# A change to a kernel

A Trainium2 kernel in raw Bass. Each change is traced through the code before it is run; then its result is given, and at the end why.

## The inputs

The reference program's inputs, by name, type and shape:

~~~text
x: float32 [3125, 256]
src: int32 [50000]
dst: int32 [50000]
L0_gnn_W: float32 [256, 256]
L0_gnn_bias: float32 [256]
L0_gnn_gamma: float32 [256]
L0_gnn_beta: float32 [256]
L0_ffn_router_w1: float32 [256, 128]
L0_ffn_router_b1: float32 [128]
L0_ffn_router_w2: float32 [128, 6]
L0_ffn_router_b2: float32 [6]
L0_ffn_expert_w1: float32 [6, 256, 256]
L0_ffn_expert_b1: float32 [6, 256]
L0_ffn_expert_w2: float32 [6, 256, 256]
L0_ffn_expert_b2: float32 [6, 256]
L0_ffn_expert_w3: float32 [6, 256, 256]
L0_ffn_expert_b3: float32 [6, 256]
~~~

## The kernel

This version passes the check below. Parts that the changes do not touch are left out, as marked.

~~~python
import concourse.bass as bass
from concourse import mybir
from contextlib import ExitStack
fp32 = mybir.dt.float32
fp16 = mybir.dt.float16
f32r = mybir.dt.float32r
i32 = mybir.dt.int32
ALU = mybir.AluOpType
ACT = mybir.ActivationFunctionType
AX = mybir.AxisListType
N, D, E = 3125, 256, 50000
P = 128
NT = -(-N // P)
FULL = N // P
LAST = N - FULL * P
DH = D // P
EP, EC = 125, 400
WIN = 16
KCH = 3
CAP = KCH * P
CNT = NT * WIN
GW = 32
GN = GW * WIN
NG = N // GN
TAILW = -(-(N - NG * GN) // WIN)
TAILN = TAILW * WIN
NPAD = NG * GN + TAILN
BK = 8
NS = GW // BK
OHR = 4
HR = 20
HLO = 64
HHI = NT * P // HLO
NEXP, H, RH = 6, 256, 128
UN = 512
UT = UN // P
UMAX = (2 * N - NEXP) // UN + NEXP
UMIN = -(-2 * N // UN)
SC = UMAX * UT
MB = 10
FW = D + NEXP
NRAW = 2 * NEXP + 6
EPS = 1e-5
XSCALE = 256.0
def build(nc, x, src, dst, W, bias, gamma, beta, rw1, rb1, rw2, rb2, w1, b1, w2, b2, w3, b3, out):
    ctx, ctx1, ctx2 = ExitStack(), ExitStack(), ExitStack()
    with ctx:
        def sb(name, shape, dt, scope=ctx):
            return scope.enter_context(nc.sbuf_tensor(name, shape, dt))
        def ps(name, shape, scope=ctx, dt=fp32):
            return scope.enter_context(nc.psum_tensor(name, shape, dt))
        def sem(name):
            return ctx.enter_context(nc.semaphore(name))
        keys_d = nc.dram_tensor("keys_d", [(E + CAP) * 2], fp32, kind="Internal").ap()
        xs_d = nc.dram_tensor("xs_d", [NT * P, D], fp32, kind="Internal").ap()
# ... lines 56 to 67 left out
        C = sb("C", [P, 2, NT, GN], fp16, ctx1)
# ... lines 69 to 79 left out
        iota_h = sb("iota_h", [P, CNT], fp16, ctx1)
# ... lines 81 to 87 left out
        ones = sb("ones", [P, P], fp32, ctx1)
        srci = sb("srci", [EP, EC], i32, ctx1)
        dsti = sb("dsti", [EP, EC], i32, ctx1)
        nexti = sb("nexti", [EP, EC], i32, ctx1)
        ti = sb("ti", [EP, 4, EC], i32, ctx1)
        dstlo = sb("dstlo", [EP, EC], fp16, ctx1)
        dsthi = sb("dsthi", [EP, EC], fp16, ctx1)
        pack = sb("pack", [EP, EC, 2], fp32, ctx1)
        padk = sb("padk", [P, 6], fp32, ctx1)
        desc = sb("desc", [EP, EC], fp32, ctx1)
        descs = sb("descs", [EP, 1], fp32, ctx1)
        mv = sb("mv", [P, NT, 2], fp32, ctx1)
        st6 = sb("st6", [P, NT, 6], fp32, ctx1)
        rstd = sb("rstd", [P, NT], fp32, ctx1)
        deg = sb("deg", [P, NT], fp32, ctx1)
        dinv = sb("dinv", [P, NT], fp32, ctx1)
        dinvs = sb("dinvs", [P, NT], fp32, ctx1)
        total = sb("total", [NT, 1], fp32, ctx1)
        rowf = sb("rowf", [1, NT * 8], fp32, ctx1)
        over = sb("over", [1, NT * 8 - 1], fp32, ctx1)
        overs = sb("overs", [1, 1], fp32, ctx1)
        row = sb("row", [1, NT * 8], i32, ctx1)
        flag = sb("flag", [1, 1], i32, ctx1)
        degr = sb("degr", [P, NT], fp32, ctx1)
        dinvz = sb("dinvz", [P, NT], fp32, ctx1)
        dstf = sb("dstf", [EP, EC], fp32, ctx1)
        goff_i = sb("goff_i", [P, NG + 1], i32, ctx1)
        gkey = sb("gkey", [EP, 1], fp32, ctx1)
        gidx = sb("gidx", [EP, 1], i32, ctx1)
        diag4 = C[:, 1, :, :].rearrange("p a b -> p (a b)").bitcast(fp32)[:, 0:(NG + 1) * GN].rearrange("p (g n) -> p g n", n=GN)
        gen_oh = C[0:EP, 0, :, :].rearrange("p a b -> p (a b)").bitcast(fp32)[:, 0:GN]
        gen_xs = C[:, 1, :, :].rearrange("p a b -> p (a b)").bitcast(fp32)
        gen_rows = ubuf[0:EP, 0, 0:D]
        hist = C[0:EP, 0, :, :].rearrange("p a b -> p (a b)")
        hist_lo = hist[:, 0:2 * HR * HLO].rearrange("p (s r n) -> p s r n", s=2, n=HLO)
        hist_hi = hist[:, 2 * HR * HLO:2 * HR * (HLO + HHI)].rearrange("p (s r n) -> p s r n", s=2, n=HHI)
        psC = [ps(f"psC{i}", [P, 512], ctx1) for i in range(4)]
        psZ = [ps(f"psZ{i}", [P, 512], ctx1) for i in range(2)]
        psY = [ps(f"psY{i}", [P, 512], ctx1) for i in range(2)]
        s_dst, s_edge, s_x, s_wt, s_cst = sem("dst_loaded"), sem("edges_loaded"), sem("x_loaded"), sem("weights_loaded"), sem("constants_ready")
        s_dve = sem("dve_step")
        s_packed, s_keys = sem("keys_packed"), sem("keys_in_dram")
        s_hoh, s_hmm = sem("degree_onehots_ready"), sem("degree_chunks_done")
        s_deg, s_cum, s_pref, s_flagmm = sem("deg_ready"), sem("cum_done"), sem("prefix_done"), sem("flag_done")
        s_cumsb, s_row, s_over = sem("totals_in_sbuf"), sem("window_starts_ready"), sem("full_windows_counted")
        s_flag = sem("flag_ready")
        s_var, s_std, s_rstd, s_xn, s_sqd = sem("var_ready"), sem("std_ready"), sem("rstd_ready"), sem("xn_ready"), sem("sqrt_deg_ready")
        s_pool = sem("pool_step")
        s_dinv, s_xhi, s_xs = sem("dinv_ready"), sem("xs_hi_ready"), sem("xs_ready")
        s_diag, s_dbmm, s_dinvb = sem("diag_ready"), sem("dinv_row_done"), sem("dinv_row_ready")
        s_turn = sem("key_loads_turn")
        s_ek = [sem(f"edge_keys_loaded{i}") for i in range(NS)]
        s_wk = sem("window_keys_ready")
        s_oh, s_cnt, s_cev = sem("onehots_ready"), sem("counts_done"), sem("counts_evicted")
        s_z, s_zev, s_y, s_yev, s_agg = sem("z_done"), sem("z_evicted"), sem("y_done"), sem("y_evicted"), sem("agg_ready")
        s_stat = sem("stats_ready")
        g_zero, g_xst, g_xsd = sem("gen_z_zeroed"), sem("gen_xs_staged"), sem("gen_xs_in_dram")
        g_row, g_oh, g_mm, g_add, g_y, g_u, g_idx, g_idx2 = (sem("gen_rows_gathered"), sem("gen_onehot_ready"), sem("gen_product_done"),
                                              sem("gen_z_added"), sem("gen_y_done"), sem("gen_u_ready"), sem("gen_index_ready"), sem("gen_key_ready"))
        g_turn = sem("gen_turn")
        windows = NG * GW + TAILW
        def parity(g):
            return g % 2 if isinstance(g, int) else bass.ds(g % 2, 1)
        def agg_at(g, m, cols):
            return agg[:, bass.ds(GN * g + m * NPAD, cols)]
        block = ctx1.enter_context(nc.Block())
        @block.sync
        def _(sp):
            sp.dma_start(dsti[:], dst.rearrange("(p c) -> p c", p=EP)).then_inc(s_dst, 16)
            sp.dma_start(srci[:], src.rearrange("(p c) -> p c", p=EP)).then_inc(s_edge, 16)
            sp.dma_start(nexti[0:EP - 1, :], dst[1:1 + (EP - 1) * EC].rearrange("(p c) -> p c", p=EP - 1)).then_inc(s_edge, 16)
            sp.dma_start(nexti[EP - 1:EP, 0:EC - 1], dst[1 + (EP - 1) * EC:E].rearrange("(p c) -> p c", p=1)).then_inc(s_edge, 16)
            sp.dma_start(nexti[EP - 1:EP, EC - 1:EC], dst[E - 1:E].rearrange("(p c) -> p c", p=1)).then_inc(s_edge, 16)
            sp.dma_start(wgcn[:], W.rearrange("(k p) n -> p k n", p=P)).then_inc(s_wt, 16)
            with nc.allow_non_contiguous_dma(reason="bias, one value per partition"):
                sp.dma_start(biasT[:], bias.rearrange("(k p) -> p k", p=P)).then_inc(s_wt, 16)
            sp.wait_ge(s_packed, 2)
            sp.dma_start(keys_d[0:2 * E].rearrange("(p c) -> p c", p=EP), pack[:].rearrange("p c k -> p (c k)")).then_inc(s_keys, 16)
            sp.dma_start(keys_d[2 * E:2 * (E + CAP)].rearrange("(p c) -> p c", p=P), padk[:]).then_inc(s_keys, 16)
            sp.wait_ge(s_keys, 32)
            sp.wait_ge(s_row, 1)
            def load_keys(first, count, slot):
                for w in range(count):
                    at = sp.value_load(row[0:1, bass.ds(first + w, 1)], min_val=0, max_val=2 * E)
                    sp.dma_start(ekeys[:, slot, w, :, :].rearrange("p k c -> p (k c)"),
                                 keys_d[bass.ds(at, 2 * CAP)].rearrange("(p c) -> p c", p=P)).then_inc(s_ek[slot], 16)
            for slot in range(NS):
                load_keys(BK * slot, BK, slot)
            with sp.Fori(1, NG) as g:
                for slot in range(NS):
                    sp.wait_ge(s_oh, GW * (g - 1) + BK * (slot + 1))
                    sp.sem_inc(s_turn, 1)
                    load_keys(GW * g + BK * slot, BK, slot)
            sp.wait_ge(s_oh, GW * (NG - 1) + BK)
            load_keys(GW * NG, TAILW, 0)
            with nc.allow_non_contiguous_dma(reason="one value per partition"):
                sp.dma_start(gammaT[:], gamma.rearrange("(k p) -> p k", p=P)).then_inc(t_gb, 16)
                sp.dma_start(betaT[:], beta.rearrange("(k p) -> p k", p=P)).then_inc(t_gb, 16)
                sp.dma_start(rb1T[:], rb1.rearrange("(k p) -> p k", p=P)).then_inc(t_w, 16)
                sp.dma_start(rw1s[:], rw1.rearrange("(k p) n -> p k n", p=P)).then_inc(t_w, 16)
                sp.dma_start(rw2s[:], rw2).then_inc(t_w, 16)
                sp.dma_start(rb2b[:], rb2.rearrange("(o n) -> o n", o=1).to_broadcast([P, NEXP])).then_inc(t_w, 16)
                for layer, b in enumerate((b1, b2)):
                    for m in range(DH):
                        sp.dma_start(b12T[:, :, layer, m], b[:, P * m:P * m + P].rearrange("e p -> p e")).then_inc(t_raw, 16)
            sp.dma_start(b3b[:].rearrange("p e d -> p (e d)"), b3.rearrange("(o e) d -> o (e d)", o=1).to_broadcast([P, NEXP * D])).then_inc(t_raw, 16)
        @block.gpsimd
        def _(gp):
            nc.gpsimd.iota(iota_i[:], pattern=[[1, GN]], base=0, channel_multiplier=0)
            nc.gpsimd.iota(diff_i[:], pattern=[[1, P]], base=0, channel_multiplier=-1)
            nc.gpsimd.iota(mask_i[:], pattern=[[WIN, 8]], base=0, channel_multiplier=-1)
            nc.gpsimd.iota(goff_i[:], pattern=[[-GN, NG + 1]], base=0, channel_multiplier=0)
            nc.gpsimd.iota(win_i[:], pattern=[[CNT, windows]], base=0, channel_multiplier=0).then_inc(s_cst, 1)
            for t in range(NT):
                gp.wait_ge(s_pool, t + 1)
                nc.gpsimd.tensor_tensor(xx[:, t, :], xx[:, t, :], xn[:, t, :], ALU.add).then_inc(s_xn, 1)
            gp.wait_ge(s_flag, 1)
            general = gp.value_load(flag[0:1, 0:1], min_val=0, max_val=2 * E)
            with gp.If(general > 0):
                gp.wait_ge(g_xst, 1)
                gp.dma_start(xs_d.rearrange("(t p) d -> p t d", p=P), gen_xs[:, :].rearrange("p (t d) -> p t d", t=NT)).then_inc(g_xsd, 16)
                gp.wait_ge(g_xsd, 16)
                with gp.Fori(0, NG + 1) as g:
                    with gp.Fori(0, EC) as c:
                        gp.wait_ge(g_add, (EC + 1) * g + c + 1)
                        nc.gpsimd.tensor_copy(gidx[:], srci[:, bass.ds(c, 1)]).then_inc(g_idx, 1)
                        gp.wait_ge(g_idx, EC * g + c + 1)
                        gp.sem_inc(g_turn, 1)
                        gp.indirect_dma_start(out=gen_rows, out_offset=None, in_=xs_d[:, :],
                                              in_offset=bass.IndirectOffsetOnAxis(ap=gidx[:, 0:1], axis=0)).then_inc(g_row, 16)
        @block.scalar
        def _(act):
            act.dma_start(xx[:, 0:FULL, :], x[0:FULL * P, :].rearrange("(t p) d -> p t d", p=P)).then_inc(s_x, 16)
            act.wait_ge(s_cst, 2)
            act.dma_start(xx[0:LAST, FULL, :], x[FULL * P:N, :]).then_inc(s_x, 16)
            act.wait_ge(s_var, 1)
            nc.scalar.activation(rstd[:], mv[:, :, 1], ACT.Sqrt, bias=eps1[:]).then_inc(s_std, 1)
            act.wait_ge(s_rstd, 1)
            for t in range(NT):
                nc.scalar.activation(xn[:, t, :], xx[:, t, :], ACT.Identity, bias=nmr[:, t:t + 1], scale=rstd[:, t:t + 1]).then_inc(s_pool, 1)
            act.wait_ge(s_deg, 1)
            nc.scalar.activation(dinv[:], deg[:], ACT.Sqrt).then_inc(s_sqd, 1)
            for g in range(NG + 1):
                act.wait_ge(s_dbmm, g + 1)
                cols = GN if g < NG else P
                nc.scalar.activation(dinvb[:, GN * g:GN * g + cols], psZ[g % 2][:, 0:cols], ACT.Copy).then_inc(s_dinvb, 1)
            def evict_z(g, h, cols):
                act.wait_ge(s_z, 2 * g + h + 1)
                nc.scalar.activation(zbuf[:, h, 0:cols], psZ[h][:, 0:cols], ACT.Copy).then_inc(s_zev, 1)
            def add_bias(g, cols):
                for m in range(DH):
                    act.wait_ge(s_yev, 2 * g + m + 1)
                    at = agg_at(g, m, cols)
                    nc.scalar.activation(at, ubuf[:, m, 0:cols], ACT.Identity, bias=biasT[:, m:m + 1]).then_inc(s_agg, 1)
            def step(g, wins, sums, lagged, cols, zcols=GN):
                for w in range(wins):
                    act.wait_ge(s_cnt, GW * g + w + 1)
                    nc.scalar.activation(C[:, parity(g), :, WIN * w:WIN * w + WIN],
                                         psC[w % 4][:, 0:CNT].rearrange("p (s n) -> p s n", s=NT), ACT.Copy).then_inc(s_cev, 1)
                    if isinstance(g, int) and g == 0 and w < NT:
                        if w == 0:
                            act.wait_ge(s_dinv, 1)
                            act.wait_ge(s_pool, NT)
                        nc.scalar.activation(xs[:, 0, w, :], xn[:, w, :], ACT.Copy, scale=dinvs[:, w:w + 1]).then_inc(s_xhi, 1)
                    if w == 12 and lagged:
                        add_bias(g - 2, GN)
                    if sums and w == 17:
                        if lagged:
                            act.wait_ge(s_y, 2 * (g - 1))
                        evict_z(g - 1, 0, zcols)
                    if lagged and w == 1:
                        evict_z(g - 2, 1, GN)
                if wins < GW:
                    add_bias(g - 2, GN)
                    act.wait_ge(s_y, 2 * (g - 1))
                    evict_z(g - 1, 0, zcols)
                    evict_z(g - 1, 1, zcols)
            step(0, GW, False, False, GN)
            step(1, GW, True, False, GN)
            act.wait_ge(s_xs, NT)
            act.wait_ge(s_xn, NT)
            with act.Fori(2, NG) as g:
                step(g, GW, True, True, GN)
            step(NG, TAILW, True, True, GN)
            step(NG + 1, 0, True, True, GN, TAILN)
            add_bias(NG, TAILN)
        @block.vector
        def _(dve):
            chain = [0]
            def link(ins):
                chain[0] += 1
                ins.then_inc(s_dve, 1)
                dve.wait_ge(s_dve, chain[0])
            nc.vector.memset(eps1[:], EPS)
            nc.vector.memset(ones[:], 1.0)
            nc.vector.memset(padk[:], -float(CNT * (windows + 1)))
            nc.vector.memset(xx[:, FULL, :], 0.0).then_inc(s_cst, 1)
            dve.wait_ge(s_cst, 2)
            nc.vector.tensor_copy(iota_h[:], iota_i[:, 0:CNT])
            nc.vector.tensor_copy(win_off[:], win_i[:])
            nc.vector.tensor_scalar(ident16[:], diff_i[:], 0.0, None, ALU.is_equal)
            nc.vector.tensor_scalar(identf[:], diff_i[:], 0.0, None, ALU.is_equal)
            nc.vector.tensor_scalar(below[:], mask_i[:], 0.0, None, ALU.is_gt)
            nc.vector.tensor_scalar(upper[:], diff_i[0:NT, 0:NT], 0.0, None, ALU.is_gt)
            dve.wait_ge(s_dst, 16)
            nc.vector.tensor_scalar(ti[:, 0, :], dsti[:], HLO - 1, None, ALU.bitwise_and)
            link(nc.vector.tensor_scalar(ti[:, 1, :], dsti[:], 6, None, ALU.logical_shift_right))
            nc.vector.tensor_copy(dstlo[:], ti[:, 0, :])
            link(nc.vector.tensor_copy(dsthi[:], ti[:, 1, :]))
            dve.wait_ge(s_edge, 64)
            nc.vector.tensor_scalar(ti[:, 0, :], srci[:], 7, 4, ALU.logical_shift_right, ALU.logical_shift_left)
            nc.vector.tensor_scalar(ti[:, 1, :], dsti[:], 4, None, ALU.logical_shift_right)
            nc.vector.tensor_scalar(ti[:, 2, :], dsti[:], WIN - 1, None, ALU.bitwise_and)
            link(nc.vector.tensor_scalar(ti[:, 3, :], srci[:], P - 1, None, ALU.bitwise_and))
            nc.vector.tensor_copy(pack[:, :, 0], ti[:, 3, :]).then_inc(s_packed, 1)
            link(nc.vector.scalar_tensor_tensor(dstf[:], ti[:, 1, :], float(CNT), ti[:, 0, :], ALU.mult, ALU.add))
            nc.vector.tensor_tensor(pack[:, :, 1], dstf[:], ti[:, 2, :], ALU.add).then_inc(s_packed, 1)
            dve.wait_ge(s_x, 32)
            for t in range(NT):
                last = nc.vector.bn_stats(st6[:, t, :], xx[:, t, :])
            link(last)
            for t in range(NT):
                last = nc.vector.bn_aggr(mv[:, t, :], st6[:, t, :])
            last.then_inc(s_var, 1)
            def degree(i, slot, first):
                if not first:
                    dve.wait_ge(s_hmm, 2 * i + slot - 1)
                at = bass.ds(2 * HR * i + HR * slot, HR)
                nc.vector.tensor_tensor(hist_lo[:, slot], iota_h[0:EP, 0:HLO].unsqueeze(1).to_broadcast([EP, HR, HLO]),
                                        dstlo[:, at].unsqueeze(2).to_broadcast([EP, HR, HLO]), ALU.is_equal)
                nc.vector.tensor_tensor(hist_hi[:, slot], iota_h[0:EP, 0:HHI].unsqueeze(1).to_broadcast([EP, HR, HHI]),
                                        dsthi[:, at].unsqueeze(2).to_broadcast([EP, HR, HHI]), ALU.is_equal).then_inc(s_hoh, 1)
            degree(0, 0, True)
            degree(0, 1, True)
            dve.wait_ge(s_std, 1)
            link(nc.vector.reciprocal(rstd[:], rstd[:]))
            nc.vector.scalar_tensor_tensor(nmr[:], mv[:, :, 0], -1.0, rstd[:], ALU.mult, ALU.mult).then_inc(s_rstd, 1)
            with dve.Fori(1, EC // HR // 2) as i:
                degree(i, 0, False)
                degree(i, 1, False)
            dve.wait_ge(s_hmm, EC // HR)
            counts = psC[0][0:HLO, 0:HHI].rearrange("p (t k) -> p k t", k=2)
            nc.vector.tensor_copy(degr[0:HLO, :], counts[:, 0, :])
            link(nc.vector.tensor_copy(degr[HLO:P, :], counts[:, 1, :]))
            nc.vector.tensor_scalar(deg[:], degr[:], 1.0, 1.0, ALU.add, ALU.max).then_inc(s_deg, 1)
            dve.wait_ge(s_cum, 1)
            nc.vector.tensor_copy(total[:], psY[0][0:NT, 0:1]).then_inc(s_cumsb, 1)
            dve.wait_ge(s_pref, 1)
            nc.vector.tensor_scalar(row[:], psY[1][0:1, 0:NT * 8], 2.0, None, ALU.mult).then_inc(s_row, 1)
            link(nc.vector.tensor_copy(rowf[:], psY[1][0:1, 0:NT * 8]))
            link(nc.vector.tensor_tensor(over[:], rowf[:, 1:NT * 8], rowf[:, 0:NT * 8 - 1], ALU.subtract))
            link(nc.vector.tensor_scalar(over[:], over[:], float(CAP), None, ALU.is_gt))
            nc.vector.reduce_sum(overs[:], over[:], AX.X)
            link(nc.vector.tensor_tensor(desc[:], dsti[:], nexti[:], ALU.is_gt))
            nc.vector.reduce_sum(descs[:], desc[:], AX.X).then_inc(s_over, 1)
            nc.vector.tensor_copy(dstf[:], dsti[:])
            dve.wait_ge(s_sqd, 1)
            link(nc.vector.reciprocal(dinv[:], dinv[:]))
            nc.vector.tensor_scalar(dinvz[:], dinv[:], 1.0 / XSCALE, None, ALU.mult)
            link(nc.vector.tensor_scalar(dinvs[:], dinv[:], XSCALE, None, ALU.mult))
            for g in range(NG + 1):
                k = 4 if g < NG else 1
                ins = nc.vector.tensor_tensor(diag4[:, g, 0:k * P].rearrange("p (k n) -> p k n", k=k),
                                              identf[:].unsqueeze(1).to_broadcast([P, k, P]),
                                              dinvz[:, 4 * g:4 * g + k].unsqueeze(2).to_broadcast([P, k, P]), ALU.mult)
                ins.then_inc(s_diag, 1)
            dve.wait_ge(s_diag, 1)
# ... lines 355 to 357 left out
            def neighbour_u(g, cols):
                for m in range(DH):
                    dve.wait_ge(s_y, 2 * g + m + 1)
                    nc.vector.tensor_tensor(ubuf[:, m, 0:cols], psY[m][:, 0:cols], dinvb[:, bass.ds(GN * g, cols)],
                                            ALU.mult).then_inc(s_yev, 1)
            def norm_stats(g, cols):
                for m in range(DH):
                    dve.wait_ge(s_agg, 2 * g + m + 1)
                    nc.vector.bn_stats(stats[:, m, bass.ds(g, 1), :].rearrange("p a b -> p (a b)"), agg_at(g, m, cols)).then_inc(s_stat, 1)
            def step(g, wins, lagged):
                for w in range(wins):
                    at, slot = GW * g + w, w // BK
                    if w % BK == 0:
                        n = min(BK, wins)
                        dve.wait_ge(s_ek[slot], 16 * BK * g + 16 * n)
                        if not (isinstance(g, int) and g == 0):
                            dve.wait_ge(s_oh, GW * (g - 1) + BK * (slot + 1))
                        nc.vector.tensor_tensor(wkeys[:, slot, 0:n, :], ekeys[:, slot, 0:n, :, 1],
                                                win_off[:, bass.ds(at, n)].unsqueeze(2).to_broadcast([P, n, KCH]),
                                                ALU.subtract).then_inc(s_wk, 1)
                        dve.wait_ge(s_wk, NS * g + slot + 1)
                    if not (isinstance(g, int) and g == 0 and w < OHR):
                        dve.wait_ge(s_cnt, at - OHR + 1)
                    r = w % OHR
                    for k in range(KCH):
# ... lines 383 to 399 left out
            with dve.Fori(2, NG) as g:
                step(g, GW, True)
            step(NG, TAILW, True)
            step(NG + 1, 0, True)
            neighbour_u(NG, TAILN)
            norm_stats(NG, N - NG * GN)
            general = dve.value_load(flag[0:1, 0:1], min_val=0, max_val=2 * E)
            with dve.If(general > 0):
                dve.wait_ge(s_stat, 2 * (NG + 1))
                nc.vector.tensor_tensor(gen_xs[:, :], xs[:, 0, :, :].rearrange("p t d -> p (t d)"),
                                        xs[:, 1, :, :].rearrange("p t d -> p (t d)"), ALU.add).then_inc(g_xst, 1)
                def gen_group(g, cols, valid):
                    base = (EC + 1) * g
                    dve.wait_ge(g_mm, base + 1)
                    nc.vector.tensor_copy(zbuf[:, 0, 0:cols], psZ[0][:, 0:cols])
                    nc.vector.tensor_copy(zbuf[:, 1, 0:cols], psZ[1][:, 0:cols]).then_inc(g_add, 1)
                    with dve.Fori(0, EC) as c:
                        dve.wait_ge(g_add, base + c + 1)
                        nc.vector.tensor_tensor(gkey[:], dstf[:, bass.ds(c, 1)], goff_i[0:EP, bass.ds(g, 1)], ALU.add).then_inc(g_idx2, 1)
                        dve.wait_ge(g_idx2, EC * g + c + 1)
                        nc.vector.tensor_scalar(gen_oh[:, 0:cols], iota_i[0:EP, 0:cols], gkey[:, 0:1], None, ALU.is_equal).then_inc(g_oh, 1)
                        dve.wait_ge(g_mm, base + c + 2)
                        nc.vector.tensor_tensor(zbuf[:, 0, 0:cols], zbuf[:, 0, 0:cols], psZ[0][:, 0:cols], ALU.add)
                        nc.vector.tensor_tensor(zbuf[:, 1, 0:cols], zbuf[:, 1, 0:cols], psZ[1][:, 0:cols], ALU.add).then_inc(g_add, 1)
                    dve.wait_ge(g_y, 2 * g + 2)
                    for m in range(DH):
                        at = agg_at(g, m, cols)
                        nc.vector.tensor_tensor(at, psY[m][:, 0:cols], dinvb[:, bass.ds(GN * g, cols)], ALU.mult).then_inc(g_u, 1)
                        dve.wait_ge(g_u, 4 * g + 2 * m + 1)
                        nc.vector.tensor_scalar(at, at, biasT[:, m:m + 1], None, ALU.add).then_inc(g_u, 1)
                        dve.wait_ge(g_u, 4 * g + 2 * m + 2)
                        nc.vector.bn_stats(stats[:, m, bass.ds(g, 1), :].rearrange("p a b -> p (a b)"), agg_at(g, m, valid))
                with dve.Fori(0, NG) as g:
                    gen_group(g, GN, GN)
                gen_group(NG, TAILN, N - NG * GN)
        @block.tensor
        def _(pe):
            def degree(i, slot, first, final):
                pe.wait_ge(s_hoh, 2 * i + slot + 1)
                for r in range(HR):
                    last = nc.tensor.matmul(psC[0][0:HLO, 0:HHI], hist_lo[:, slot, r, :], hist_hi[:, slot, r, :],
                                            start=(first and r == 0), stop=(final and r == HR - 1))
                last.then_inc(s_hmm, 1)
            degree(0, 0, True, False)
            degree(0, 1, False, False)
            with pe.Fori(1, EC // HR // 2 - 1) as i:
                degree(i, 0, False, False)
                degree(i, 1, False, False)
            degree(EC // HR // 2 - 1, 0, False, False)
            degree(EC // HR // 2 - 1, 1, False, True)
            pe.wait_ge(s_deg, 1)
            nc.tensor.matmul(psY[0][0:NT, 0:1], degr[:], ones[:, 0:1], start=True, stop=True).then_inc(s_cum, 1)
            starts = psY[1][0:1, 0:NT * 8].rearrange("p (t j) -> p j t", j=8)
            for j in range(8):
                nc.tensor.matmul(starts[:, j, :], below[:, j:j + 1], degr[:], start=(j == 0), stop=False)
            pe.wait_ge(s_cumsb, 1)
            for j in range(8):
                last = nc.tensor.matmul(starts[:, j, :], total[:], upper[:], start=False, stop=(j == 7))
            last.then_inc(s_pref, 1)
            pe.wait_ge(s_over, 1)
            nc.tensor.matmul(psY[0][0:1, 16:17], descs[:], ones[0:EP, 0:1], start=True, stop=False)
            nc.tensor.matmul(psY[0][0:1, 16:17], overs[:], ones[0:1, 0:1], start=False, stop=True).then_inc(s_flagmm, 1)
            for g in range(NG + 1):
                cols = GN if g < NG else P
                pe.wait_ge(s_diag, g + 1)
                if g >= 2:
                    pe.wait_ge(s_dinvb, g - 1)
                nc.tensor.matmul(psZ[g % 2][:, 0:cols], ones[:], diag4[:, g, 0:cols], start=True, stop=True).then_inc(s_dbmm, 1)
            pe.wait_ge(s_dinvb, NG + 1)
            def sum_parts(g, h, cols, tiles):
                parts = [(p, s) for p in range(2) for s in range(NT)]
                for i, (p, s) in enumerate(parts):
                    yield dict(out=psZ[h][:, 0:cols], lhsT=xs[:, p, s, P * h:P * h + P], rhs=C[:, parity(g), s, 0:cols],
                               start=(i == 0), stop=False)
                for j in range(tiles):
                    n = min(P, cols - P * j)
                    for p in range(2):
                        t = bass.ds(4 * g + j, 1)
                        yield dict(out=psZ[h][:, P * j:P * j + n],
                                   lhsT=xs[:, p, t, P * h:P * h + P].rearrange("p a b -> p (a b)") if not isinstance(g, int) else xs[:, p, 4 * g + j, P * h:P * h + P],
                                   rhs=ident16[:, 0:n], start=False, stop=(j == tiles - 1 and p == 1))
            def products(g, cols, done=s_y):
                for m in range(DH):
                    for k in range(DH):
                        last = nc.tensor.matmul(psY[m][:, 0:cols], wgcn[:, k, P * m:P * m + P], zbuf[:, k, 0:cols],
                                                start=(k == 0), stop=(k == DH - 1))
                    last.then_inc(done, 1)
            def run(todo, n):
                for _ in range(n):
                    m = next(todo, None)
                    if m is None:
                        return
                    final = m["stop"]
                    ins = nc.tensor.matmul(m["out"], m["lhsT"], m["rhs"], start=m["start"], stop=m["stop"])
                    if final:
                        ins.then_inc(s_z, 1)
            def step(g, wins, sums, lagged, third=True, cols=GN, tiles=4):
                todo = [iter(())] * 2
                if sums:
                    todo = [sum_parts(g - 1, h, cols, tiles) for h in range(DH)]
                for w in range(wins):
# ... lines 501 to 507 left out
                    if sums and w == 1:
                        pe.wait_ge(s_cev, GW * g)
                        pe.wait_ge(s_zev, 2 * g - 3) if lagged else pe.wait_ge(s_xs, NT)
                    if sums and 1 <= w < 16:
                        run(todo[0], 4)
# ... lines 513 to 541 left out
            with pe.If(general > 0):
                def gen_group(g, cols, tiles):
                    base = (EC + 1) * g
                    for h in range(DH):
                        for j in range(tiles):
                            n = min(P, cols - P * j)
                            for p in range(2):
                                t = bass.ds(4 * g + j, 1)
                                last = nc.tensor.matmul(psZ[h][:, P * j:P * j + n], xs[:, p, t, P * h:P * h + P].rearrange("p a b -> p (a b)"),
                                                        ident16[:, 0:n], start=(p == 0 and j == 0), stop=(j == tiles - 1 and p == 1))
                    last.then_inc(g_mm, 1)
                    with pe.Fori(0, EC) as c:
                        pe.wait_ge(g_row, 16 * (EC * g + c) + 16)
                        pe.wait_ge(g_oh, EC * g + c + 1)
                        for h in range(DH):
                            last = nc.tensor.matmul(psZ[h][:, 0:cols], gen_rows[:, P * h:P * h + P], gen_oh[:, 0:cols], start=True, stop=True)
                        last.then_inc(g_mm, 1)
                    pe.wait_ge(g_add, base + EC + 1)
                    products(g, cols, g_y)
                pe.wait_ge(g_xst, 1)
# ... lines 562 to 590 left out
        SH = 16
# ... lines 592 to 609 left out
        f_d = nc.dram_tensor("f_d", [N, FW], fp32, kind="Internal").ap()
# ... lines 611 to 628 left out
        GROUPS = NG + 1
        rb_, hb = (r1, r2), ((h1h, h1l), (h2h, h2l))
        fparts = ((fuh, ful), (h1h, h1l))
        def tiles_of(g):
            return 4 if g < NG else 1
        def rows_of(t):
            return P if t < FULL else TAILN
        def units_loop(engine, step, finish):
            step(0, 0)
            step(1, 1)
# ... lines 639 to 645 left out
            for u in range(UMIN, UMAX):
                with engine.If(many > u):
                    step(u, u % 2)
                    with engine.If(many < u + 2):
                        finish(u, u % 2)
        def after(u, first):
            return not isinstance(u, int) or u >= first
        def three(into, pairs):
            last = None
            terms = [(a[i], b[j]) for a, b in pairs for i, j in ((0, 0), (0, 1), (1, 0))]
            for n, (a, b) in enumerate(terms):
                last = nc.tensor.matmul(into, a, b, start=(n == 0), stop=(n == len(terms) - 1))
            return last
        block2 = ctx2.enter_context(nc.Block())
        @block2.sync
        def _(sp):
            for layer, w in enumerate((w1, w2)):
                for e in range(NEXP):
                    sp.dma_start(wraw12[:, e, layer], w[e].rearrange("(k p) n -> p k n", p=P)).then_inc(t_raw, 16)
            sp.dma_start(wraw3[:].rearrange("p e k n -> p (e k) n"), w3.rearrange("e (k p) n -> p (e k) n", p=P)).then_inc(t_raw, 16)
            sp.wait_ge(t_x1, NT)
            sp.dma_start(out[0:FULL * P, :].rearrange("(t p) d -> p t d", p=P), xx[:, 0:FULL, :]).then_inc(t_init, 16)
            sp.dma_start(out[FULL * P:N, :], xx[0:LAST, FULL, :]).then_inc(t_init, 16)
            for g in range(GROUPS):
                sp.wait_ge(t_f, g + 1)
                if g < NG:
                    sp.dma_start(f_d[GN * g:GN * (g + 1), 0:D].rearrange("(t p) d -> p t d", p=P), ftok[:, 4 * g:4 * g + 4, :]).then_inc(t_fd, 16)
                else:
                    sp.dma_start(f_d[FULL * P:N, 0:D], ftok[0:LAST, FULL, :]).then_inc(t_fd, 16)
            sp.wait_ge(t_gate, 1)
            with nc.allow_non_contiguous_dma(reason="the gates at the end of the rows"):
                sp.dma_start(f_d[0:FULL * P, D:FW].rearrange("(t p) e -> p t e", p=P), gate[:, 0:FULL, :]).then_inc(t_fd, 16)
                sp.dma_start(f_d[FULL * P:N, D:FW], gate[0:LAST, FULL, :]).then_inc(t_fd, 16)
        @block2.gpsimd
        def _(gp):
# ... lines 681 to 683 left out
            nc.gpsimd.iota(order_i[:], pattern=[[1, P]], base=0, channel_multiplier=-1)
            nc.gpsimd.iota(token_i[:], pattern=[[P, NT]], base=1, channel_multiplier=1).then_inc(t_tab, 1)
            gp.wait_ge(t_w, 16 * 4)
            nc.gpsimd.tensor_copy(rw1h[:], rw1s[:]).then_inc(t_rw, 1)
            gp.wait_ge(t_rw, 1)
            nc.gpsimd.tensor_tensor(rw1l[:], rw1s[:], rw1h[:].bitcast(fp32), ALU.subtract).then_inc(t_rw, 1)
            gp.wait_ge(t_slots, 1)
            gp.wait_ge(t_fd, 16 * (GROUPS + 2))
            gp.wait_ge(t_init, 32)
            def gather(v, X):
                if after(v, 2):
                    gp.wait_ge(u_T, 2 * v - 2)
                    gp.wait_ge(u_fc, v - 1)
                    gp.sem_inc(t_gp, 1)
                nc.gpsimd.tensor_copy(gidx2[:, X, :], gidx_all[:, bass.ds(UT * v, UT)]).then_inc(u_gix, 1)
                gp.wait_ge(u_gix, v + 1)
                gp.sem_inc(t_gp, 1)
                for j in range(UT):
                    gp.indirect_dma_start(out=frows[:, X, j, :], out_offset=None, in_=f_d[:, :],
                                          in_offset=bass.IndirectOffsetOnAxis(ap=gidx2[:, X, j:j + 1], axis=0)).then_inc(u_g[X], 16)
            def scatter(v, X):
                gp.wait_ge(u_y, UT * v + UT)
                if after(v, 1):
                    gp.wait_ge(u_sc, 16 * UT * v)
                gp.sem_inc(t_gp, 1)
                nc.gpsimd.tensor_copy(sidx[:], sidx_all[:, bass.ds(UT * v, UT)]).then_inc(u_six, 1)
                gp.wait_ge(u_six, v + 1)
                gp.sem_inc(t_gp, 1)
                for j in range(UT):
                    gp.indirect_dma_start(out=out[:, :], out_offset=bass.IndirectOffsetOnAxis(ap=sidx[:, j:j + 1], axis=0),
                                          in_=ybuf[:, X, j, :], in_offset=None, bounds_check=N - 1, oob_is_err=False,
                                          compute_op=ALU.add).then_inc(u_sc, 16)
# ... lines 716 to 742 left out
        def _(act):
# ... lines 744 to 746 left out
            for g in range(GROUPS):
                cols = GN if g < NG else TAILN
                for m in range(DH):
                    at = agg[:, m * NPAD + GN * g:m * NPAD + GN * g + cols]
                    nc.scalar.activation(at, at, ACT.Relu, bias=bnb[:, m:m + 1], scale=bna[:, m:m + 1]).then_inc(t_relu, 1)
            act.wait_ge(t_v2, 1)
            nc.scalar.activation(rstd2[:], mv2[:, :, 1], ACT.Sqrt, bias=eps1[:]).then_inc(t_s2, 1)
# ... lines 754 to 769 left out
            for i in range(2 * NT // MB):
                at = slice(MB * i, MB * i + MB)
                act.wait_ge(t_eq, i + 1)
                nc.scalar.activation(slot_hi[:, at, 1, :], slot_eq[:, at, :], ACT.Copy, scale=lane_no[:, 0:1]).then_inc(t_lane, 1)
            def first_weights(u, X):
                if after(u, 2):
                    act.wait_ge(u_r[1], 2 * u - 2)
                act.sem_inc(t_act, 1)
                e = act.value_load(expert_of[0:1, bass.ds(u, 1)], min_val=0, max_val=NEXP - 1)
                nc.scalar.activation(b12u[:, X], b12T[:, bass.ds(e, 1)].rearrange("p o l m -> p (o l) m"), ACT.Copy).then_inc(u_w12h, 1)
                nc.scalar.activation(w12h[:, X], wraw12[:, bass.ds(e, 1)].rearrange("p o l k n -> p (o l) k n"), ACT.Copy).then_inc(u_w12h, 1)
            def last_weights(u, X):
                if after(u, 2):
                    act.wait_ge(u_l3, 2 * u - 2)
                act.sem_inc(t_act, 1)
                e = act.value_load(expert_of[0:1, bass.ds(u, 1)], min_val=0, max_val=NEXP - 1)
                nc.scalar.activation(w3h[:, X], wraw3[:, bass.ds(e, 1)].rearrange("p o k n -> p (o k) n"), ACT.Copy).then_inc(u_w3h, 1)
            def high_part(u):
                for m in range(DH):
                    act.wait_ge(u_T, 2 * u + m + 1)
                    nc.scalar.activation(fuh[:, m, :], bank[m][:], ACT.Copy).then_inc(u_fh, 1)
            def relu_parts(u, X, layer):
                for m in range(DH):
                    act.wait_ge(u_l[layer], 2 * u + m + 1)
                    src_, b = bank[2 + 2 * layer + m][:], b12u[:, X, layer, m:m + 1]
                    nc.scalar.activation(rb_[layer][:, m, :], src_, ACT.Relu, bias=b)
                    nc.scalar.activation(hb[layer][0][:, m, :], src_, ACT.Relu, bias=b).then_inc(u_r[layer], 1)
            def act_step(u, X):
                if not isinstance(u, int) or u < UMAX - 1:
                    first_weights(u + 1, 1 - X)
                act.wait_ge(u_w12h, 2 * u + 1)
                relu_parts(u, X, 0)
                if not isinstance(u, int) or u < UMAX - 1:
                    high_part(u + 1)
                last_weights(u, X)
                relu_parts(u, X, 1)
# ... lines 806 to 811 left out
        def _(dve):
            chain = [0]
            def link(ins):
                chain[0] += 1
                ins.then_inc(t_dve, 1)
                dve.wait_ge(t_dve, chain[0])
# ... lines 818 to 878 left out
            link(nc.vector.reduce_max(m1[:], lg[:], AX.X))
            nc.vector.tensor_tensor(lg[:], lg[:], m1[:].unsqueeze(2).to_broadcast(bc), ALU.subtract).then_inc(t_sub, 1)
            dve.wait_ge(t_exp, 1)
            link(nc.vector.reduce_sum(m2[:], pr[:], AX.X))
            link(nc.vector.reciprocal(m2[:], m2[:]))
            link(nc.vector.tensor_tensor(pr[:], pr[:], m2[:].unsqueeze(2).to_broadcast(bc), ALU.mult))
            def pick(top, chosen):
                link(nc.vector.reduce_max(top[:], pr[:], AX.X))
                link(nc.vector.tensor_tensor(eq[:], pr[:], top[:].unsqueeze(2).to_broadcast(bc), ALU.is_equal))
                link(nc.vector.tensor_tensor(eq[:], eq[:], rank[:].unsqueeze(1).to_broadcast(bc), ALU.mult))
                link(nc.vector.reduce_max(mk[:], eq[:], AX.X))
                link(nc.vector.tensor_tensor(chosen[:], eq[:], mk[:].unsqueeze(2).to_broadcast(bc), ALU.is_equal))
# ... lines 891 to 929 left out
            for i in range(2 * NT // MB):
                at = slice(MB * i, MB * i + MB)
                lo_, hi_, no_ = (f[:, at].unsqueeze(2) for f in flat)
                nc.vector.tensor_tensor(slot_eq[:, at, :], lane_h[:, 0:SC].unsqueeze(1).to_broadcast([P, MB, SC]), hi_.to_broadcast([P, MB, SC]), ALU.is_equal).then_inc(t_eq, 1)
                nc.vector.tensor_tensor(slot_lo[:, at, :], lane_h[:].unsqueeze(1).to_broadcast([P, MB, P]), lo_.to_broadcast([P, MB, P]), ALU.is_equal)
                dve.wait_ge(t_eq, i + 1)
                nc.vector.tensor_tensor(slot_hi[:, at, 0, :], slot_eq[:, at, :], no_.to_broadcast([P, MB, SC]), ALU.mult).then_inc(t_moh, 1)
            dve.wait_ge(t_e2, 1)
            link(nc.vector.tensor_scalar(g1[:], e2[:], 1.0, None, ALU.add))
# ... lines 939 to 958 left out
            def first_weights(u, X):
                e = dve.value_load(expert_of[0:1, bass.ds(u, 1)], min_val=0, max_val=NEXP - 1)
                dve.wait_ge(u_w12h, 2 * u + 2)
                nc.vector.tensor_tensor(w12l[:, X], wraw12[:, bass.ds(e, 1)].rearrange("p o l k n -> p (o l) k n"), w12h[:, X].bitcast(fp32),
                                        ALU.subtract).then_inc(u_w12, 1)
            def last_weights(u, X):
                e = dve.value_load(expert_of[0:1, bass.ds(u, 1)], min_val=0, max_val=NEXP - 1)
                dve.wait_ge(u_w3h, u + 1)
                nc.vector.tensor_tensor(w3l[:, X], wraw3[:, bass.ds(e, 1)].rearrange("p o k n -> p (o k) n"), w3h[:, X].bitcast(fp32),
                                        ALU.subtract).then_inc(u_w3, 1)
            def low_rows(u, X):
                e = dve.value_load(expert_of[0:1, bass.ds(u, 1)], min_val=0, max_val=NEXP - 1)
                dve.wait_ge(u_T, 2 * u + 1)
                nc.vector.tensor_copy(sgate[:, bass.ds(UT * u, UT)].unsqueeze(2), frows[:, X, :, bass.ds(D + e, 1)]).then_inc(u_fc, 1)
                for m in range(DH):
                    dve.wait_ge(u_fh, 2 * u + m + 1)
                    nc.vector.tensor_tensor(ful[:, m, :], bank[m][:], fuh[:, m, :].bitcast(fp32), ALU.subtract).then_inc(u_fl, 1)
            def low_part(u, X, layer):
                for m in range(DH):
                    dve.wait_ge(u_r[layer], 2 * u + m + 1)
                    nc.vector.tensor_tensor(hb[layer][1][:, m, :], rb_[layer][:, m, :], hb[layer][0][:, m, :].bitcast(fp32),
                                            ALU.subtract).then_inc(u_h[layer], 1)
            def outputs(u, X):
# ... lines 982 to 984 left out
                for h in range(2):
                    dve.wait_ge(u_l3, 2 * u + h + 1)
                    nc.vector.tensor_tensor(ybuf[:, X, 2 * h:2 * h + 2, :], bank[6 + h][:].rearrange("p (j n) -> p j n", j=2),
                                            b3b[:, bass.ds(e, 1), :].to_broadcast([P, 2, D]), ALU.add).then_inc(u_ys, 1)
                dve.wait_ge(u_fc, u + 1)
                for j in range(UT):
                    if j % 2 == 0:
                        dve.wait_ge(u_ys, 2 * u + j // 2 + 1)
                    nc.vector.tensor_scalar(ybuf[:, X, j, :], ybuf[:, X, j, :], sgate[:, bass.ds(UT * u + j, 1)], None, ALU.mult).then_inc(u_y, 1)
            def dve_step(u, X):
                if not isinstance(u, int) or u < UMAX - 1:
                    first_weights(u + 1, 1 - X)
                low_part(u, X, 0)
                if not isinstance(u, int) or u < UMAX - 1:
                    low_rows(u + 1, 1 - X)
                last_weights(u, X)
                if after(u, 1):
                    outputs(u - 1, 1 - X)
                low_part(u, X, 1)
# ... lines 1004 to 1007 left out
        def _(pe):
# ... lines 1009 to 1048 left out
            nc.tensor.matmul(bank[7][:, 0:NEXP], earlier[:], base[:], start=True, stop=True)
            nc.tensor.matmul(bank[7][:, 8:8 + NEXP], ones2[:], base[:], start=True, stop=True).then_inc(t_pfx, 1)
            for i in range(2 * NT):
                if i % MB == 0:
# ... lines 1053 to 1056 left out
            def rows_unit(u, X, round_):
                pe.wait_ge(u_g[X], 16 * UT * (round_ + 1))
                for m in range(DH):
                    for j in range(UT):
                        last = nc.tensor.transpose(bank[m][:, P * j:P * j + P], frows[:, X, j, P * m:P * m + P], identf[:])
                    last.then_inc(u_T, 1)
            def layer_unit(u, X, layer):
                fhl = (fuh, ful) if layer == 0 else (h1h, h1l)
                for m in range(DH):
                    cs = slice(P * m, P * m + P)
                    three(bank[2 + 2 * layer + m][:], [((w12h[:, X, layer, k, cs], w12l[:, X, layer, k, cs]), (fhl[0][:, k, :], fhl[1][:, k, :]))
                                                       for k in range(DH)]).then_inc(u_l[layer], 1)
            def out_unit(u, X):
                pe.wait_ge(u_h[1], 2 * u + 2)
                pe.wait_ge(u_w3, u + 1)
                if after(u, 1):
                    pe.wait_ge(u_ys, 2 * u)
                for h in range(2):
                    for j in (2 * h, 2 * h + 1):
                        last = three(bank[6 + h][:, D * (j % 2):D * (j % 2) + D],
                                     [((h2h[:, k, P * j:P * j + P], h2l[:, k, P * j:P * j + P]), (w3h[:, X, k, :], w3l[:, X, k, :])) for k in range(DH)])
                    last.then_inc(u_l3, 1)
            def pe_step(u, X):
                pe.wait_ge(u_w12, u + 1)
                pe.wait_ge(u_fl, 2 * u + 2)
                layer_unit(u, X, 0)
                if not isinstance(u, int) or u < UMAX - 1:
                    rows_unit(u + 1, 1 - X, (u + 1) // 2)
                if after(u, 1):
                    out_unit(u - 1, 1 - X)
                pe.wait_ge(u_h[0], 2 * u + 2)
                layer_unit(u, X, 1)
# ... lines 1089 to 1091 left out
_INS = ["x", "src", "dst", "L0_gnn_W", "L0_gnn_bias", "L0_gnn_gamma", "L0_gnn_beta",
# ... lines 1093 to 1095 left out
def kernel(**inputs):
# ... lines 1097 to 1102 left out
    for name in _INS:
        a = _np.ascontiguousarray(inputs[name])
        arrays[f"in_{name}"] = a
        args.append(nc.dram_tensor(f"in_{name}", a.shape, _mybir.dt.from_np(a.dtype), kind="ExternalInput").ap())
    args.append(nc.dram_tensor("out_0", [N, D], fp32, kind="ExternalOutput").ap())
# ... lines 1108 to 1111 left out
~~~

## The check

Each version is built for the chip and then run in the instruction-level simulator with its race detector on. The run must end, and the outputs must be finite and agree with the reference within bounds. A version can fail by a data race, a semaphore race, a deadlock, NaN or inf, wrong values, a read of memory that it has not written, or a refusal by the build. The simulator fills memory that was never written with NaN and refuses most reads of bytes that still belong to an earlier tile.

## Change 1, to the kernel above

~~~diff
--- before.py
+++ after.py
@@ -29,6 +29,8 @@
 NS = GW // BK
 OHR = 4
 HR = 20
+HS = 4
+ROUNDS = EC // HR // HS
 HLO = 64
 HHI = NT * P // HLO
 NEXP, H, RH = 6, 256, 128
@@ -119,15 +121,15 @@
         gen_xs = C[:, 1, :, :].rearrange("p a b -> p (a b)").bitcast(fp32)
         gen_rows = ubuf[0:EP, 0, 0:D]
         hist = C[0:EP, 0, :, :].rearrange("p a b -> p (a b)")
-        hist_lo = hist[:, 0:2 * HR * HLO].rearrange("p (s r n) -> p s r n", s=2, n=HLO)
-        hist_hi = hist[:, 2 * HR * HLO:2 * HR * (HLO + HHI)].rearrange("p (s r n) -> p s r n", s=2, n=HHI)
+        hist_lo = hist[:, 0:HS * HR * HLO].rearrange("p (s r n) -> p s r n", s=HS, n=HLO)
+        hist_hi = hist[:, HS * HR * HLO:HS * HR * (HLO + HHI)].rearrange("p (s r n) -> p s r n", s=HS, n=HHI)
         psC = [ps(f"psC{i}", [P, 512], ctx1) for i in range(4)]
         psZ = [ps(f"psZ{i}", [P, 512], ctx1) for i in range(2)]
         psY = [ps(f"psY{i}", [P, 512], ctx1) for i in range(2)]
         s_dst, s_edge, s_x, s_wt, s_cst = sem("dst_loaded"), sem("edges_loaded"), sem("x_loaded"), sem("weights_loaded"), sem("constants_ready")
         s_dve = sem("dve_step")
         s_packed, s_keys = sem("keys_packed"), sem("keys_in_dram")
-        s_hoh, s_hmm = sem("degree_onehots_ready"), sem("degree_chunks_done")
+        s_dk, s_hoh, s_hoh2, s_hmm = sem("degree_keys_ready"), sem("degree_onehots_ready"), sem("degree_onehots_ready_pool"), sem("degree_chunks_done")
         s_deg, s_cum, s_pref, s_flagmm = sem("deg_ready"), sem("cum_done"), sem("prefix_done"), sem("flag_done")
         s_cumsb, s_row, s_over = sem("totals_in_sbuf"), sem("window_starts_ready"), sem("full_windows_counted")
         s_flag = sem("flag_ready")
@@ -135,7 +137,7 @@
         s_pool = sem("pool_step")
         s_dinv, s_xhi, s_xs = sem("dinv_ready"), sem("xs_hi_ready"), sem("xs_ready")
         s_diag, s_dbmm, s_dinvb = sem("diag_ready"), sem("dinv_row_done"), sem("dinv_row_ready")
-        s_turn = sem("key_loads_turn")
+        s_turn, s_gturn = sem("key_loads_turn"), sem("pool_degree_turn")
         s_ek = [sem(f"edge_keys_loaded{i}") for i in range(NS)]
         s_wk = sem("window_keys_ready")
         s_oh, s_cnt, s_cev = sem("onehots_ready"), sem("counts_done"), sem("counts_evicted")
@@ -146,6 +148,12 @@
                                               sem("gen_z_added"), sem("gen_y_done"), sem("gen_u_ready"), sem("gen_index_ready"), sem("gen_key_ready"))
         g_turn = sem("gen_turn")
         windows = NG * GW + TAILW
+        def degree_onehots(engine, i, j):
+            at = bass.ds(HS * HR * i + HR * j, HR)
+            engine.tensor_tensor(hist_lo[:, j], iota_h[0:EP, 0:HLO].unsqueeze(1).to_broadcast([EP, HR, HLO]),
+                                 dstlo[:, at].unsqueeze(2).to_broadcast([EP, HR, HLO]), ALU.is_equal)
+            return engine.tensor_tensor(hist_hi[:, j], iota_h[0:EP, 0:HHI].unsqueeze(1).to_broadcast([EP, HR, HHI]),
+                                        dsthi[:, at].unsqueeze(2).to_broadcast([EP, HR, HHI]), ALU.is_equal)
         def parity(g):
             return g % 2 if isinstance(g, int) else bass.ds(g % 2, 1)
         def agg_at(g, m, cols):
@@ -198,6 +206,12 @@
             nc.gpsimd.iota(mask_i[:], pattern=[[WIN, 8]], base=0, channel_multiplier=-1)
             nc.gpsimd.iota(goff_i[:], pattern=[[-GN, NG + 1]], base=0, channel_multiplier=0)
             nc.gpsimd.iota(win_i[:], pattern=[[CNT, windows]], base=0, channel_multiplier=0).then_inc(s_cst, 1)
+            gp.wait_ge(s_dk, 1)
+            degree_onehots(nc.gpsimd, 0, HS - 1).then_inc(s_hoh2, 1)
+            with gp.Fori(1, ROUNDS) as i:
+                gp.wait_ge(s_hmm, HS * i)
+                gp.sem_inc(s_gturn, 1)
+                degree_onehots(nc.gpsimd, i, HS - 1).then_inc(s_hoh2, 1)
             for t in range(NT):
                 gp.wait_ge(s_pool, t + 1)
                 nc.gpsimd.tensor_tensor(xx[:, t, :], xx[:, t, :], xn[:, t, :], ALU.add).then_inc(s_xn, 1)
@@ -293,7 +307,14 @@
             nc.vector.tensor_scalar(ti[:, 0, :], dsti[:], HLO - 1, None, ALU.bitwise_and)
             link(nc.vector.tensor_scalar(ti[:, 1, :], dsti[:], 6, None, ALU.logical_shift_right))
             nc.vector.tensor_copy(dstlo[:], ti[:, 0, :])
-            link(nc.vector.tensor_copy(dsthi[:], ti[:, 1, :]))
+            nc.vector.tensor_copy(dsthi[:], ti[:, 1, :]).then_inc(s_dk, 1)
+            dve.wait_ge(s_dk, 1)
+            def degree(i, first=False):
+                for j in range(HS - 1):
+                    if not first:
+                        dve.wait_ge(s_hmm, HS * (i - 1) + j + 1)
+                    degree_onehots(nc.vector, i, j).then_inc(s_hoh, 1)
+            degree(0, True)
             dve.wait_ge(s_edge, 64)
             nc.vector.tensor_scalar(ti[:, 0, :], srci[:], 7, 4, ALU.logical_shift_right, ALU.logical_shift_left)
             nc.vector.tensor_scalar(ti[:, 1, :], dsti[:], 4, None, ALU.logical_shift_right)
@@ -309,22 +330,12 @@
             for t in range(NT):
                 last = nc.vector.bn_aggr(mv[:, t, :], st6[:, t, :])
             last.then_inc(s_var, 1)
-            def degree(i, slot, first):
-                if not first:
-                    dve.wait_ge(s_hmm, 2 * i + slot - 1)
-                at = bass.ds(2 * HR * i + HR * slot, HR)
-                nc.vector.tensor_tensor(hist_lo[:, slot], iota_h[0:EP, 0:HLO].unsqueeze(1).to_broadcast([EP, HR, HLO]),
-                                        dstlo[:, at].unsqueeze(2).to_broadcast([EP, HR, HLO]), ALU.is_equal)
-                nc.vector.tensor_tensor(hist_hi[:, slot], iota_h[0:EP, 0:HHI].unsqueeze(1).to_broadcast([EP, HR, HHI]),
-                                        dsthi[:, at].unsqueeze(2).to_broadcast([EP, HR, HHI]), ALU.is_equal).then_inc(s_hoh, 1)
-            degree(0, 0, True)
-            degree(0, 1, True)
+            degree(1)
             dve.wait_ge(s_std, 1)
             link(nc.vector.reciprocal(rstd[:], rstd[:]))
             nc.vector.scalar_tensor_tensor(nmr[:], mv[:, :, 0], -1.0, rstd[:], ALU.mult, ALU.mult).then_inc(s_rstd, 1)
-            with dve.Fori(1, EC // HR // 2) as i:
-                degree(i, 0, False)
-                degree(i, 1, False)
+            with dve.Fori(2, ROUNDS) as i:
+                degree(i)
             dve.wait_ge(s_hmm, EC // HR)
             counts = psC[0][0:HLO, 0:HHI].rearrange("p (t k) -> p k t", k=2)
             nc.vector.tensor_copy(degr[0:HLO, :], counts[:, 0, :])
@@ -434,19 +445,20 @@
                 gen_group(NG, TAILN, N - NG * GN)
         @block.tensor
         def _(pe):
-            def degree(i, slot, first, final):
-                pe.wait_ge(s_hoh, 2 * i + slot + 1)
-                for r in range(HR):
-                    last = nc.tensor.matmul(psC[0][0:HLO, 0:HHI], hist_lo[:, slot, r, :], hist_hi[:, slot, r, :],
-                                            start=(first and r == 0), stop=(final and r == HR - 1))
-                last.then_inc(s_hmm, 1)
-            degree(0, 0, True, False)
-            degree(0, 1, False, False)
-            with pe.Fori(1, EC // HR // 2 - 1) as i:
-                degree(i, 0, False, False)
-                degree(i, 1, False, False)
-            degree(EC // HR // 2 - 1, 0, False, False)
-            degree(EC // HR // 2 - 1, 1, False, True)
+            def degree(i, first, final):
+                for j in range(HS):
+                    if j < HS - 1:
+                        pe.wait_ge(s_hoh, (HS - 1) * i + j + 1)
+                    else:
+                        pe.wait_ge(s_hoh2, i + 1)
+                    for r in range(HR):
+                        last = nc.tensor.matmul(psC[0][0:HLO, 0:HHI], hist_lo[:, j, r, :], hist_hi[:, j, r, :],
+                                                start=(first and j == 0 and r == 0), stop=(final and j == HS - 1 and r == HR - 1))
+                    last.then_inc(s_hmm, 1)
+            degree(0, True, False)
+            with pe.Fori(1, ROUNDS - 1) as i:
+                degree(i, False, False)
+            degree(ROUNDS - 1, False, True)
             pe.wait_ge(s_deg, 1)
             nc.tensor.matmul(psY[0][0:NT, 0:1], degr[:], ones[:, 0:1], start=True, stop=True).then_inc(s_cum, 1)
             starts = psY[1][0:1, 0:NT * 8].rearrange("p (t j) -> p j t", j=8)
~~~

### Trace

1. Hunks in order.
 - Constants: `HS = 4`, `ROUNDS = EC // HR // HS` = 400/20/4 = 5.
 - `hist_lo`/`hist_hi` go from 2 slots to 4 inside `C[0:EP, 0]`.
 - New semaphores `s_dk`, `s_hoh2`, `s_gturn`.
 - `degree_onehots(engine, i, j)` becomes shared between engines.
 - GpSimd produces slot 3 of every round, before its `xx`+`xn` loop.
 - DVE: the `link` on `dsthi` becomes an increment and wait on `s_dk`. Round 0 moves ahead of the `s_edge` wait, round 1 stands before the `s_std` wait, and rounds 2..4 are in a loop.
 - PE: the degree loop has 4 slots and waits on `s_hoh` or `s_hoh2`. It accumulates in `psC[0][0:64, 0:50]`.

2. Space of the views. `C[0:EP, 0]` holds NT*GN = 25*512 = 12800 fp16 elements. HHI = 25*128/64 = 50. `hist_lo` takes 4*20*64 = 5120 elements, and `hist_hi` runs from 5120 to 80*114 = 9120. Both fit in plane 0. `diag4` and `gen_xs` live in plane 1. No allocation grows.

3. Chunk coverage. `at` starts at 80*i + 20*j. Round 0 gives 0, 20, 40, 60; round 2 gives 160..220; round 4 gives 320, 340, 360, 380, ending at 400 = EC. DVE takes j = 0..2 and GpSimd j = 3, so each edge column is counted once. `degree(1)` and `Fori(2, 5)` cover DVE rounds 1..4, and GpSimd does 0 and 1..4.

4. Does GpSimd read `iota_h`, `dstlo` and `dsthi` after they are written? `iota_h` is copied by DVE before the `link` on `ti[:, 1, :]`. `dstlo` is the copy directly before `nc.vector.tensor_copy(dsthi[:], ti[:, 1, :]).then_inc(s_dk, 1)`. The Trainium skill's PSUM page states the VectorE queue is strict FIFO and that engine-attached updates fire on completion, so `s_dk` = 1 stands behind all three writes. `gp.wait_ge(s_dk, 1)` precedes the first read. No printed line rewrites these buffers later.

5. What went with the removed `link`? It ordered DVE's own reads of `dstlo` and `dsthi`, and the later overwrite of `ti[:, 0]` and `ti[:, 1]`. `dve.wait_ge(s_dk, 1)` directly after the copy does the same. `chain[0]` is counted in Python, so one link fewer lowers both the increments and the later thresholds together. No printed wait uses a fixed `s_dve` number.

6. PE consumption on DVE slots. The wait is `s_hoh >= 3*i + j + 1`. Round 0: 1, 2, 3. Round 2: 7, 8, 9. Round 4: 13, 14, 15. DVE increments once per chunk in the same order, on the `hist_hi` instruction that follows `hist_lo`, for 15 in total. These agree.

7. PE consumption on GpSimd's slot. The wait is `s_hoh2 >= i + 1`, 1 to 5, with one increment per round. Could `hist_lo[:, 3]` be unfinished when the `hist_hi` instruction completes? The GPSIMD page says consecutive Pool instructions are no barrier between cores, but each core serves its own 16 partitions in order and completion joins all eight cores. Completion of the second instruction therefore implies each core has finished its share of the first. The second instruction reads nothing the first wrote, so that page's stale-read hazard has no reader here.

8. Slot reuse. PE increments `s_hmm` once per chunk, so chunk (i, j) raises it to 4*i + j + 1.
 - DVE waits for `HS * (i - 1) + j + 1`: round 1 gives 1, 2, 3; round 2 gives 5, 6, 7; round 4 gives 13, 14, 15. Each is exactly the PE release of the same slot one round before.
 - GpSimd waits for `HS * i`: 4, 8, 12, 16. Chunk (i-1, 3) raises to 4*(i-1)+4 = 4*i, which matches.
 - Two engines write `hist`, but at different j, so the bytes are disjoint. No overwrite precedes its read.

9. Semaphore races. Would one counter mixing DVE and GpSimd increments let PE pass on the wrong producer? The producers are split: `s_hoh` is raised by DVE alone, `s_hoh2` by GpSimd alone, `s_hmm` by PE alone and `s_dk` by DVE alone. All waits are monotone `>=` and nothing is cleared. `s_gturn` is raised and never waited on in the printed lines.

10. Deadlock. DVE gives round 0 without waiting on PE. PE chunks 0..2 need only that, and chunk 3 needs GpSimd, which needs `s_dk` plus its own iotas. DVE had waited for `s_cst` >= 2 earlier; the GpSimd half is raised before GpSimd's `s_dk` wait, so there is no cycle. DVE `degree(1)` needs `s_hmm` 1..3, obtainable after round 0. ACT's Sqrt needs `s_var`, raised before `degree(1)`, so `s_std` arrives. DVE rounds 2..4 then run; PE round 4 needs GpSimd round 4, which needs `s_hmm` 16 from PE round 3. GpSimd reaches the `xx` additions only afterwards; ACT's `s_xn` wait comes after `step(1, ...)`, while the degree loop needs no `s_xn`. The order is acyclic.

11. Accumulation. `start` is true only at round 0, j = 0, r = 0, and `stop` only at round 4, j = 3, r = 19. PE runs 0, 1..3, 4. One accumulation group is open in `psC[0]`. DVE reads after `s_hmm >= 20` = EC // HR, the final count. The 400 K=125 products are the same sum of small integers.

12. Later use of plane 0. ACT's `step(0)` writes `C[:, 0]` after `s_cnt`, which PE raises after its degree work. PE has waited on `s_hoh2` 5 and `s_hoh` 15, so the GpSimd writes are ordered before ACT's through PE. The lines that raise `s_cnt` are left out. GpSimd's later `xx` loop follows its own degree work and keeps its `s_pool` waits.

13. Operand legality. GpSimd receives `tensor_tensor` with fp16 SBUF inputs and output, 3-D patterns with broadcast, start partition 0 and a register offset. None touches PSUM. The printed code already runs `tensor_tensor` and a register-offset read on GpSimd. The Trainium skill does not say whether `is_equal` on fp16 is accepted there; this is the remaining doubt. The start address steps by 20 elements, so it is element aligned. Three more semaphores stay below the 256 on the core, of which some are reserved, by the printed count.

14. Weighing. No count, range or order came out wrong. The riskiest new access is GpSimd's rewrite of slot 3 while PE multiplies; `gp.wait_ge(s_hmm, HS * i)` closes it, and `pe.wait_ge(s_hoh2, i + 1)` closes the other direction. The forecast is a pass, with a small remainder for a builder refusal of the GpSimd compare.

Verdict before the run: it passes the check (chance of passing: 90 in 100).

### Result

The version was refused by the build.

~~~text
AssertionError: tensor_tensor on nc.gpsimd: is_equal with in0 dt.float16, in1 dt.float16 and out dt.float16 has no Pool-engine datapath: with a floating-point out the Pool engine runs only pow, or add, subtract and mult on floating-point inputs (neuron-cc: NCC_IBIR766 "the Pool engine only supports pow/add/subtract/mult for float TensorTensor", or NCC_IXCG966 / NCC_IXCG083 when in0 is a 32- or 64-bit integer); use nc.vector.tensor_tensor
  line 1120, in kernel: build(nc, *args)
  line 202, in build: @block.gpsimd
  line 210, in _: degree_onehots(nc.gpsimd, 0, HS - 1).then_inc(s_hoh2, 1)
  line 153, in degree_onehots: engine.tensor_tensor(hist_lo[:, j], iota_h[0:EP, 0:HLO].unsqueeze(1).to_broadcast([EP, HR, HLO]),
~~~

## Trying a fix

Step 13 left this as a doubt; the build settles it. The message refuses `is_equal` with fp16 inputs and an fp16 out in `tensor_tensor` on `nc.gpsimd`, first at the `hist_lo` line reached from `degree_onehots(nc.gpsimd, 0, HS - 1)`. Change 1 set it off by passing `nc.gpsimd` to the shared helper. The `hist_hi` compare and both compares of the `Fori` call have the same fault. The message permits `subtract` on floating-point inputs. This repair keeps GpSimd's part of slot 3 without a compare there: it writes the differences, and DVE turns them into one-hots in place with `tensor_scalar` against 0.0. PE must then wait for DVE's result, not for `s_hoh2`, so `s_hoh` rises four times a round.

~~~diff
--- before.py
+++ after.py
@@ -149,10 +149,10 @@
         g_turn = sem("gen_turn")
         windows = NG * GW + TAILW
-        def degree_onehots(engine, i, j):
+        def degree_onehots(engine, i, j, op):
             at = bass.ds(HS * HR * i + HR * j, HR)
             engine.tensor_tensor(hist_lo[:, j], iota_h[0:EP, 0:HLO].unsqueeze(1).to_broadcast([EP, HR, HLO]),
-                                 dstlo[:, at].unsqueeze(2).to_broadcast([EP, HR, HLO]), ALU.is_equal)
+                                 dstlo[:, at].unsqueeze(2).to_broadcast([EP, HR, HLO]), op)
             return engine.tensor_tensor(hist_hi[:, j], iota_h[0:EP, 0:HHI].unsqueeze(1).to_broadcast([EP, HR, HHI]),
-                                        dsthi[:, at].unsqueeze(2).to_broadcast([EP, HR, HHI]), ALU.is_equal)
+                                        dsthi[:, at].unsqueeze(2).to_broadcast([EP, HR, HHI]), op)
         def parity(g):
             return g % 2 if isinstance(g, int) else bass.ds(g % 2, 1)
@@ -208,9 +208,9 @@
             nc.gpsimd.iota(win_i[:], pattern=[[CNT, windows]], base=0, channel_multiplier=0).then_inc(s_cst, 1)
             gp.wait_ge(s_dk, 1)
-            degree_onehots(nc.gpsimd, 0, HS - 1).then_inc(s_hoh2, 1)
+            degree_onehots(nc.gpsimd, 0, HS - 1, ALU.subtract).then_inc(s_hoh2, 1)
             with gp.Fori(1, ROUNDS) as i:
                 gp.wait_ge(s_hmm, HS * i)
                 gp.sem_inc(s_gturn, 1)
-                degree_onehots(nc.gpsimd, i, HS - 1).then_inc(s_hoh2, 1)
+                degree_onehots(nc.gpsimd, i, HS - 1, ALU.subtract).then_inc(s_hoh2, 1)
             for t in range(NT):
                 gp.wait_ge(s_pool, t + 1)
@@ -314,5 +314,8 @@
                     if not first:
                         dve.wait_ge(s_hmm, HS * (i - 1) + j + 1)
-                    degree_onehots(nc.vector, i, j).then_inc(s_hoh, 1)
+                    degree_onehots(nc.vector, i, j, ALU.is_equal).then_inc(s_hoh, 1)
+                dve.wait_ge(s_hoh2, i + 1)
+                nc.vector.tensor_scalar(hist_lo[:, HS - 1], hist_lo[:, HS - 1], 0.0, None, ALU.is_equal)
+                nc.vector.tensor_scalar(hist_hi[:, HS - 1], hist_hi[:, HS - 1], 0.0, None, ALU.is_equal).then_inc(s_hoh, 1)
             degree(0, True)
             dve.wait_ge(s_edge, 64)
@@ -448,8 +451,5 @@
             def degree(i, first, final):
                 for j in range(HS):
-                    if j < HS - 1:
-                        pe.wait_ge(s_hoh, (HS - 1) * i + j + 1)
-                    else:
-                        pe.wait_ge(s_hoh2, i + 1)
+                    pe.wait_ge(s_hoh, HS * i + j + 1)
                     for r in range(HR):
                         last = nc.tensor.matmul(psC[0][0:HLO, 0:HHI], hist_lo[:, j, r, :], hist_hi[:, j, r, :],
~~~

GpSimd now runs only `subtract` on fp16, with small exact integers, and a difference is zero exactly where the keys match. The chain is GpSimd, `s_hoh2`, DVE, `s_hoh`, PE, `s_hmm`, GpSimd, so slot 3 is rewritten only after its products. Round 0 needs no PE, and DVE finishes each round before it waits for the next, so no cycle forms. `s_hoh` ends at 20. The remaining risk is a fault behind the refusal, such as a race. Chance of passing: 86 in 100.

The patched version passed the check.

The run confirms that the build accepts GpSimd's `subtract` on these fp16 operands and that the check finds no race, deadlock or wrong value; the patched version was not run on a chip. The patch cures the fault. It gives up GpSimd's compare and some overlap: DVE handles slot 3 as well, and waits for `s_hoh2`, behind PE's whole previous round, before going on. No run tested a hunk alone.

## Why change 1 failed

The rule comes from the build's message: whether the Pool engine can run a `tensor_tensor` depends on the ALU operation together with the dtypes, and a compare with a floating-point output is outside it. Before the change these lines were protected because both compares of `degree` were written as `nc.vector.tensor_tensor`, so the rule never applied to them.

On a chip. The build refuses this version, so no program exists and nothing reaches a chip.

The trace in hindsight. Step 14 went wrong in its weighing. Step 13 had named the doubt about `is_equal` on fp16, but step 14 called GpSimd's rewrite of slot 3 the riskiest new access and kept a refusal as a small remainder, and the verdict left 10 in 100 for every failure. Memory space, start partition, rank and alignment were checked; the pairing of operation, engine and dtype was not settled. "The printed code already runs `tensor_tensor`" supported only other operations. The printed GpSimd `tensor_tensor` calls use `ALU.add` on `xx` and `xn`, and `ALU.subtract` for `rw1l`. Every printed `is_equal` stood on `nc.vector`. That shows no precedent in the printed code for the new use, although the rule itself comes only from the message.

The counts in steps 2, 3, 6, 7, 8 and 11 hold on recount: 9120 of 12800 elements, 15 increments of `s_hoh`, 5 of `s_hoh2` and 20 of `s_hmm`. Since the build refused the version, its own ordering was not run. The patched version passed with the same `s_hmm` waits, but with DVE between GpSimd and PE on slot 3, so PE's direct wait on `s_hoh2` stays untested.

To carry over. When a change puts a `tensor_tensor` on `nc.gpsimd`, check the ALU operation together with the input and output dtypes. By the build's message, a `tensor_tensor` with a floating-point output on the Pool engine allows only `pow`, or `add`, `subtract` and `mult` on floating-point inputs.
